# A change to a kernel

A Trainium2 kernel in raw Bass. Each change is traced through the code before it is run; then its result is given, and at the end why.

## The inputs

The reference program's inputs, by name, type and shape:

~~~text
x: float32 [4, 256, 256]
ctx_1024: float32 [4, 256, 128]
L0_xattn_in_proj_w: float32 [256, 128]
L0_xattn_conv_w: float32 [256, 1, 4]
L0_xattn_conv_b: float32 [256]
L0_xattn_x_proj_w: float32 [40, 256]
L0_xattn_dt_proj_w: float32 [256, 8]
L0_xattn_dt_proj_b: float32 [256]
L0_xattn_A_log: float32 [256, 16]
L0_xattn_D: float32 [256]
L0_ffn_router_w: float32 [64, 256]
L0_ffn_w_gate: float32 [64, 128, 256]
L0_ffn_w_up: float32 [64, 128, 256]
L0_ffn_w_down: float32 [64, 256, 128]
~~~

## The kernel

This version passes the check below. Parts that the changes do not touch are left out, as marked.

~~~python
from contextlib import ExitStack
import numpy as np
import concourse.bass as bass
from concourse import mybir
F32 = mybir.dt.float32
BF16 = mybir.dt.bfloat16
U32 = mybir.dt.uint32
U16 = mybir.dt.uint16
ALU = mybir.AluOpType
ACT = mybir.ActivationFunctionType
AX_X = mybir.AxisListType.X
P = 128
NB, L, DM, DI = 4, 256, 128, 256
H = 256
NS, KC, R = 16, 4, 8
E, TOPK, I = 64, 8, 128
C2 = DI // P
T = NB * L
NT = T // P
HN = NS // 2
STEPS = NB * C2 * 2
SPB = C2 * 2
LN_EPS = 1e-5
C_FIRST = (0, 0, 0, 3, NS // 2)
C_GROUPS = (0, 1, 3, 6, NS // 2)
DVE_FIRST = 2
DVE_SOFT = 2
CONV_BANK = (4, 7, 6, 5)
XDBL_BANK = (6, 7, 6, 7)
DT_BANK = (5, 6, 6, 6)
CAP = 192
HALF = CAP // 2
ROW = H + E + 1
SLOTS = E * CAP
OVER = SLOTS + E * T
KEY = 1 << 17
SPARE = T
WROW = 2 * C2 * I + H
RING = 8
def pool_states(s):
    return HN if s < DVE_FIRST else 6 if s < SPB + 2 else 5
def consts():
    one = 0x3F80
    sel = np.zeros((96, 2 * NS, P), np.uint16)
    for j in range(2 * NS):
        for part in range(3):
            sel[32 * part + j, j, :] = one
    ones = np.full((P, P), one, np.uint16)
    tri = np.triu(ones, 1)
    e = np.arange(E)
    over = np.broadcast_to((SLOTS + (T - CAP) * e).astype(np.float32), (P, C2, E))
    base = np.broadcast_to((KEY - CAP * e).astype(np.float32), (P, C2, E))
    return {
        "c_sel": sel.reshape(96, -1),
        "c_tri": np.concatenate([tri, ones], 1),
        "c_ident": np.eye(P, dtype=np.float32),
        "c_place": np.ascontiguousarray(np.stack([over, base], 1).reshape(P, -1)),
    }
def program(nc, d, out):
    with ExitStack() as ctx:
        def sb(name, shape, dt=F32):
            return ctx.enter_context(nc.sbuf_tensor(name, shape, dt))
        def sem(name):
            return ctx.enter_context(nc.semaphore(name))
        ps = ctx.enter_context(nc.psum_tensor("ps", [P, 8, 512], F32))
        ps_b = [ps[:, 2 * q:2 * q + 2, :].rearrange("p a f -> p (a f)") for q in range(2)]
        ps_c, ps_y, ps_prep, ps_post = (ps[:, k, :] for k in (4, 5, 6, 7))
        def c_bank(b, g):
            return ps_prep if b >= 1 and g % 2 else ps_c
        slots = nc.dram_tensor("slots", (OVER, ROW), F32, kind="Internal").ap()
        sums = [nc.dram_tensor(f"sums{q}", (T + CAP, H), F32, kind="Internal").ap() for q in range(2)]
        sel = sb("sel", [96, 2 * NS, P], BF16)
        tri = sb("tri", [P, 2, P], BF16)
        ident = sb("ident", [P, P])
        place = sb("place", [P, 2, C2 * E])
        ctx_pad = sb("ctx_pad", [P, NB, L + KC - 1])
        in_proj = sb("in_proj", [P, C2, DM])
        vecs = sb("vecs", [P, C2, KC + 3 + NS])
        xp_w = sb("xp_w", [P, C2, 104])
        dt_w = sb("dt_w", [104, DI])
        rt_w = sb("rt_w", [P, C2, E])
        scaled = sb("scaled", [P, C2, KC, DM])
        conv_w = sb("conv_w", [P, C2, KC, P])
        d_diag = sb("d_diag", [P, C2, P])
        a_exp = sb("a_exp", [P, C2, NS])
        a_neg = sb("a_neg", [P, C2, NS])
        x_sb = sb("x_sb", [P, NT, H])
        x2 = sb("x2", [P, NT, H])
        rows = sb("rows", [P, NT, ROW])
        hT = sb("hT", [P, C2, L])
        fill = sb("fill", [HALF, 2, ROW])
# ... lines 92 to 101 left out
        du = sb("du", [P, 2, C2, L])
        dA = sb("dA", [P, 2, HN, L])
        dBu = sb("dBu", [P, HN, L])
        hs = sb("hs", [P, 2, HN, L])
        c_sb = sb("c_sb", [P, 2, NS, L])
        st = sb("st", [P, NT, 6])
# ... lines 108 to 143 left out
        TH = T // 2
        hT_all = c_sb[:].rearrange("p a n l -> p (a n l)")[:, 0:C2 * T].rearrange("p (c t) -> p c t", c=C2)
        sg_all = c_sb[:].rearrange("p a n l -> p (a n l)")[:, C2 * T:C2 * T + T].rearrange("p (q t) -> p q t", q=2)
        mid_all = c_sb[:].rearrange("p a n l -> p (a n l)")[:, C2 * T + T:C2 * T + 2 * T].rearrange(
            "p (q t) -> p q t", q=2)
        w_tok = sb("w_tok", [P, 2, NT])
        back = [dA[:, q].rearrange("p n l -> p (n l)").rearrange("p (s t h) -> p s t h", s=2, h=H)
                for q in range(2)]
        s_ctx, s_small, s_const, s_x = (sem(n) for n in ("s_ctx", "s_small", "s_const", "s_x"))
        s_router = sem("s_router")
        fill_made, fill_done = sem("fill_made"), sem("fill_done")
        id_made = sem("id_made")
        diag_ready = sem("diag_ready")
        edges = sem("edges")
        dve_seq = sem("dve_seq")
        scaled_ready, taps_ready, conv_w_ready = sem("scaled_ready"), sem("taps_ready"), sem("conv_w_ready")
        act_seq, a_ready, s_ident = sem("act_seq"), sem("a_ready"), sem("s_ident")
        xc_ready, u_ready = sem("xc_ready"), sem("u_ready")
        xdbl_ready, low_ready, bc_ready, dtv_ready = (
            sem(n) for n in ("xdbl_ready", "low_ready", "bc_ready", "dtv_ready"))
        act_soft, soft_used, soft_ready, pool_seq, dt_ready = (
            sem(n) for n in ("act_soft", "soft_used", "soft_ready", "pool_seq", "dt_ready"))
        dA_ready, scan_done = sem("dA_ready"), sem("scan_done")
        b_ready, b_used, c_ready, c_copied = sem("b_ready"), sem("b_used"), sem("c_ready"), sem("c_copied")
        hc_pool, hc_dve, y_added = sem("hc_pool"), sem("hc_dve"), sem("y_added")
        z_stats, gz_ready = sem("z_stats"), sem("gz_ready")
        e1_ready = sem("e1_ready")
        z_var, z_root, x2_var, x2_root = (
            sem(n) for n in ("z_var", "z_root", "x2_var", "x2_root"))
        yg_ready, yT_ready, x2_stats, h_ready, hT_psum, hT_ready, logits_ready = (
            sem(n) for n in ("yg_ready", "yT_ready", "x2_stats", "h_ready", "hT_psum", "hT_ready", "logits_ready"))
        max_ready, ex_ready, mask_ready, rank_ready, rank_used, place_ready = (
            sem(n) for n in ("max_ready", "ex_ready", "mask_ready", "rank_ready", "rank_used", "place_ready"))
        ticked = sem("ticked")
        weights_ready = sem("weights_ready")
        sent = sem("sent")
        count_ready, flag_ready = sem("count_ready"), sem("flag_ready")
        w_loaded = [sem(f"w_loaded{i}") for i in range(RING)]
        xs_loaded = [sem(f"xs_loaded{i}") for i in range(RING)]
        added = [sem(f"added{i}") for i in range(RING)]
        xT_psum, xT_ready, gu_ready, sg_ready, mid_ready, y_ready, y_scaled, ws_ready = (
            sem(n) for n in ("xT_psum", "xT_ready", "gu_ready", "sg_ready", "mid_ready", "y_ready", "y_scaled", "ws_ready"))
        s_back, total_ready, s_out = [sem(f"s_back{i}") for i in range(2)], sem("total_ready"), sem("s_out")
        dn_w = [sem(f"dn_w{i}") for i in range(2)]
        dn_tp, dn_t, dn_wt, dn_g, dn_s, dn_m, dn_y, dn_acc = (
            sem(n) for n in ("dn_tp", "dn_t", "dn_wt", "dn_g", "dn_s", "dn_m", "dn_y", "dn_acc"))
        CB, DTB, DD, AL = KC, KC + 1, KC + 2, KC + 3
# ... lines 191 to 194 left out
        def step_of(s):
            return s // SPB, (s // 2) % C2, s % 2
        block = ctx.enter_context(nc.Block())
        @block.sync
        def _(sp):
# ... lines 200 to 227 left out
                def load_dense(e, i):
                    if not isinstance(e, int):
                        sp.wait_ge(dn_y, 2 * e - 2)
                    sp.dma_start(w_ring[:, i, :], expert_w[bass.ds(e, 1)].rearrange("e p w -> (e p) w")
                                 ).then_inc(dn_w[i], 16)
# ... lines 233 to 240 left out
            with sp.Else():
                sp.wait_ge(sent, 16 * NT * TOPK)
                def load(e, i, g):
                    if g is not None:
                        sp.wait_ge(y_ready, e - RING + 1)
                        sp.dma_start(w_ring[:, i, :], expert_w[bass.ds(e, 1)].rearrange("e p w -> (e p) w")
                                     ).then_inc(w_loaded[i], 16)
                        sp.wait_ge(added[i], 32 * g)
                    src = slot_view[bass.ds(e, 1)] if g is not None else slot_view[e:e + 1]
                    sp.dma_start(xs[:, i, :, :], src.rearrange("e p j f -> (e p) j f")).then_inc(xs_loaded[i], 16)
                for i in range(RING):
                    load(i, i, None)
                with sp.Fori(1, E // RING) as g:
                    for i in range(RING):
                        load(g * RING + i, i, g)
                for i in range(RING):
                    sp.wait_ge(added[i], 32 * (E // RING))
                for q in range(2):
                    for s in range(2):
                        src = sums[s][q * (T // 2):(q + 1) * (T // 2), :].rearrange("(t p) h -> p t h", p=P)
                        sp.dma_start(back[q][:, s], src).then_inc(s_back[q], 16)
                for q in range(2):
                    sp.wait_ge(total_ready, q + 1)
                    sp.dma_start(out_rows[:, q * (NT // 2):(q + 1) * (NT // 2), :],
                                 x2[:, q * (NT // 2):(q + 1) * (NT // 2), :]).then_inc(s_out, 16)
                sp.wait_ge(s_out, 32)
        @block.tensor
        def _(pe):
            def bank_of(b):
                return ps[:, CONV_BANK[b], :]
            def prep_x(b, c):
                if b == 2 and c == 0:
                    pe.wait_ge(bc_ready, 1)
                    pe.wait_ge(low_ready, 1)
                if b == 3 and c == 0:
                    pe.wait_ge(soft_used, 1)
                for k in range(KC):
                    mm = pe.matmul(bank_of(b)[:, c * L:(c + 1) * L], conv_w[:, c, k, :],
                                   ctx_pad[:, b, k:k + L], start=(k == 0), stop=(k == KC - 1))
                mm.then_inc(xc_ready, 1)
            def prep_bc(b):
                pe.wait_ge(u_ready, b + 1)
                if b == 0:
                    pe.wait_ge(s_const, 16 * 3)
                if b == 3:
                    pe.wait_ge(bc_ready, 2)
                    pe.wait_ge(low_ready, 2)
                o = ps[0:104, XDBL_BANK[b], 0:L]
                for c in range(C2):
                    mm = pe.matmul(o, xp_w[:, c, :], u[:, b, c, :], start=(c == 0), stop=(c == C2 - 1))
                mm.then_inc(xdbl_ready, 1)
            def prep_dt(b):
                if b == 0:
                    pe.wait_ge(low_ready, 1)
                elif b == 1:
                    pe.wait_ge(low_ready, 3)
                    pe.wait_ge(bc_ready, 3)
                else:
                    pe.wait_ge(c_copied, b * HN)
                o = ps[:, DT_BANK[b], :]
                for c in range(C2):
                    mm = pe.matmul(o[:, c * L:(c + 1) * L], dt_w[96:96 + R, c * P:(c + 1) * P],
                                   dt_low[96:96 + R, b, :], start=True, stop=True)
                mm.then_inc(dtv_ready, 1)
            def spread_b(s, q):
                b, c, h = step_of(s)
                pe.wait_ge(bc_ready, b + 1)
                if s >= 1:
                    pe.wait_ge(b_used, 2 * (s - 1) + q + 1)
                for k in range(4):
                    mm = pe.matmul(ps_b[q][:, k * L:(k + 1) * L], sel[:, h * HN + 4 * q + k, :],
                                   bc[:, b, :], start=True, stop=True)
                mm.then_inc(b_ready, 1)
            def spread_c(b, n0, n1):
                for g in range(n0, n1):
                    pe.wait_ge(bc_ready, b + 1)
                    if b == 0 and g >= 1:
                        pe.wait_ge(c_copied, g)
                    elif b >= 1:
                        pe.wait_ge(c_copied, b * HN + max(g - 1, 0))
                        if g == 1:
                            pe.wait_ge(soft_used, b + 1)
                    for k in range(2):
                        mm = pe.matmul(c_bank(b, g)[:, k * L:(k + 1) * L], sel[:, NS + 2 * g + k, :],
                                       bc[:, b, :], start=True, stop=True)
                    mm.then_inc(c_ready, 1)
            def add_states(s, half):
                b, c, h = step_of(s)
                if half == 0:
                    if s == 0:
                        pe.wait_ge(u_ready, 4)
                        pe.wait_ge(diag_ready, 1)
                    if c == 0 and h == 0 and b >= 1:
                        pe.wait_ge(yg_ready, b)
                    if h == 0:
                        pe.matmul(ps_y[:, c * L:(c + 1) * L], d_diag[:, c, :], u[:, b, c, :], start=True, stop=False)
                    pe.wait_ge(hc_pool, s + 1)
                    if s >= DVE_FIRST:
                        pe.wait_ge(hc_dve, s + 1 - DVE_FIRST)
                for n in range(half * HN // 2, (half + 1) * HN // 2):
                    mm = pe.matmul(ps_y[:, c * L:(c + 1) * L], ident[:], hs[:, s % 2, n, :],
                                   start=False, stop=(h == 1 and n == HN - 1))
                if half == 1:
                    mm.then_inc(y_added, 1)
            def turn_y(b):
                pe.wait_ge(yg_ready, b + 1)
                if b >= 1:
                    pe.wait_ge(rank_used, b)
                else:
                    pe.wait_ge(low_ready, 4)
                    pe.wait_ge(bc_ready, 4)
                for c in range(C2):
                    for lc in range(C2):
                        mm = pe.transpose(ps_post[:, lc * H + c * P:lc * H + (c + 1) * P],
                                          yg[:, c, lc * P:(lc + 1) * P], ident[:])
                mm.then_inc(yT_ready, 1)
            def turn_h(b):
                pe.wait_ge(h_ready, b + 1)
                for lc in range(C2):
                    for c in range(C2):
                        mm = pe.transpose(ps_post[:, c * L + lc * P:c * L + (lc + 1) * P],
                                          rows[:, 2 * b + lc, c * P:(c + 1) * P], ident[:])
                mm.then_inc(hT_psum, 1)
            def router(b):
                pe.wait_ge(hT_ready, b + 1)
                if b == 0:
                    pe.wait_ge(s_router, 16 * 3)
                for lc in range(C2):
                    for c in range(C2):
                        mm = pe.matmul(ps_post[:, lc * E:(lc + 1) * E],
                                       hT[:, c, lc * P:(lc + 1) * P], rt_w[:, c, :],
                                       start=(c == 0), stop=(c == C2 - 1))
                mm.then_inc(logits_ready, 1)
            def ranks(b):
                pe.wait_ge(mask_ready, b + 1)
                strict, ones = tri[:, 0, :], tri[:, 1, :]
                for lc in range(C2):
                    o = ps_post[:, 256 + lc * E:256 + (lc + 1) * E]
                    pe.matmul(o, strict, mask[:, lc, :], start=True, stop=False)
                    mm = pe.matmul(o, ones, seen[:], start=False, stop=(lc == 0))
                    if lc:
                        mm = pe.matmul(o, ones, mask[:, 0, :], start=False, stop=True)
                mm.then_inc(rank_ready, 1)
            pe.wait_ge(scaled_ready, 2)
            pe.wait_ge(s_ident, 16)
            for c in range(C2):
                for k in range(KC):
                    mm = pe.transpose(ps[:, 6 + c, k * P:(k + 1) * P], scaled[:, c, k, :], ident[:])
                mm.then_inc(taps_ready, 1)
            pe.wait_ge(conv_w_ready, 2)
            pe.wait_ge(s_ctx, 16)
            for c in range(C2):
                prep_x(0, c)
            prep_bc(0)
            prep_dt(0)
            spread_b(0, 0)
            spread_b(0, 1)
            spread_c(0, 0, 1)
            prep_x(1, 0)
            spread_c(0, 1, 2)
            prep_x(1, 1)
            prep_x(2, 0)
            spread_c(0, 2, 3)
            prep_x(2, 1)
            for s in range(STEPS):
                b, c, h = step_of(s)
                k = s % SPB
                groups = C_FIRST if b == 0 else C_GROUPS
                if b >= 1 and k == 1:
                    turn_y(b - 1)
                if s == 1:
                    spread_c(0, 5, 6)
                if s == 2:
                    prep_bc(3)
                if s >= 1:
                    add_states(s - 1, 0)
                if s == 1:
                    spread_c(0, 6, 7)
                if b >= 1 and k == 2:
                    turn_h(b - 1)
                if s + 1 < STEPS:
                    spread_b(s + 1, 0)
                if b >= 1 and k == 2:
                    router(b - 1)
                if s >= 1:
                    add_states(s - 1, 1)
                if s == 1:
                    spread_c(0, 7, 8)
                if s + 1 < STEPS:
                    spread_b(s + 1, 1)
                if s == 0:
                    spread_c(0, 3, 4)
                    prep_x(3, 0)
                    prep_x(3, 1)
                    spread_c(0, 4, 5)
                if s == 1:
                    prep_bc(1)
                    prep_bc(2)
                if (s == 2 or b >= 1 and k == 0) and b + 1 < NB:
                    prep_dt(b + 1)
                if b >= 1 and k == 3:
                    ranks(b - 1)
                if b + 1 < NB:
                    spread_c(b + 1, groups[k], groups[k + 1])
            for half in range(2):
                add_states(STEPS - 1, half)
            turn_y(NB - 1)
            turn_h(NB - 1)
            router(NB - 1)
            ranks(NB - 1)
            pe.wait_ge(place_ready, NB)
            pe.matmul(ps_post[:, 0:E], tri[:, 1, :], seen[:], start=True, stop=True).then_inc(count_ready, 1)
            def turn(e, i, g):
                pe.wait_ge(xs_loaded[i], 16 * (g + 1))
                if not (isinstance(e, int) and e < 2):
                    pe.wait_ge(xT_ready, e - 1)
                for j in range(2):
                    for c in range(C2):
                        mm = pe.transpose(ps[:, i % 2, c * CAP + j * HALF:c * CAP + (j + 1) * HALF],
                                          xs[:, i, j, c * P:(c + 1) * P], ident[0:HALF, 0:HALF])
                mm.then_inc(xT_psum, 1)
            def gate_up(e, i, g):
                pe.wait_ge(w_loaded[i], 16 * (g + 1))
                pe.wait_ge(xT_ready, e + 1)
                if not (isinstance(e, int) and e < 2):
                    pe.wait_ge(mid_ready, e - 1)
                for m in range(2):
                    for c in range(C2):
                        w = w_ring[:, i, (m * C2 + c) * I:(m * C2 + c + 1) * I]
                        mm = pe.matmul(ps[:, 2 + i % 2, m * 256:m * 256 + CAP], w, xT[:, i % 2, c, :],
                                       start=(c == 0), stop=(c == C2 - 1))
                mm.then_inc(gu_ready, 1)
            def down(e, i, g):
                pe.wait_ge(mid_ready, e + 1)
                if not (isinstance(e, int) and e < 2):
                    pe.wait_ge(y_scaled, e - 1)
                for j in range(2):
                    mm = pe.matmul(ps[0:HALF, 4 + i % 2, j * H:(j + 1) * H],
                                   mid[:, i % 2, j * HALF:(j + 1) * HALF], w_ring[:, i, 2 * C2 * I:WROW],
                                   start=True, stop=True)
                mm.then_inc(y_ready, 1)
# ... lines 482 to 516 left out
            with pe.Else():
# ... lines 518 to 523 left out
                with pe.Fori(1, E // RING) as g:
                    for i in range(RING):
                        e = g * RING + i
                        turn(e, i, g)
                        gate_up(e - 1, (i - 1) % RING, g if i >= 1 else g - 1)
                        down(e - 2, (i - 2) % RING, g if i >= 2 else g - 1)
                gate_up(E - 1, RING - 1, E // RING - 1)
                down(E - 2, RING - 2, E // RING - 1)
                down(E - 1, RING - 1, E // RING - 1)
        @block.scalar
        def _(act):
            def copy_c(b, n0, n1):
                for g in range(n0, n1):
                    if g == 0 and b >= 2:
                        act.wait_ge(hc_pool, SPB * (b - 1))
                        act.wait_ge(hc_dve, SPB * (b - 1) - DVE_FIRST)
                    act.wait_ge(c_ready, b * HN + g + 1)
                    act.activation(c_sb[:, b % 2, 2 * g:2 * g + 2, :].rearrange("p n l -> p (n l)"),
                                   c_bank(b, g), ACT.Copy).then_inc(c_copied, 1)
            def silu_u(b):
                act.wait_ge(xc_ready, C2 * (b + 1))
                for c in range(C2):
                    last = act.activation(u[:, b, c, :], ps[:, CONV_BANK[b], c * L:(c + 1) * L], ACT.Silu,
                                          bias=vecs[:, c, CB:CB + 1])
                last.then_inc(u_ready, 1)
            def silu_z(b):
                if b == 0:
                    act.wait_ge(z_stats, 1)
                for c in range(C2):
                    t = 2 * b + c
                    last = act.activation(gz[:, b, c, :], x_sb[:, t, :], ACT.Silu, bias=nmr[:, t, :],
                                          scale=rstd[:, t, :])
                last.then_inc(gz_ready, 1)
            def prep_low(b):
                act.wait_ge(xdbl_ready, b + 1)
                act.activation(dt_low[96:96 + R, b, :], ps[96:96 + R, XDBL_BANK[b], 0:L],
                               ACT.Copy).then_inc(low_ready, 1)
            def prep_soft(b):
# ... lines 562 to 569 left out
                for c in range(C2):
                    last = act.activation(dt_pos[:, c, :], src[:, c * L:(c + 1) * L], ACT.Relu,
                                          bias=vecs[:, c, DTB:DTB + 1])
                last.then_inc(soft_used, 1)
                act.wait_ge(act_soft, 2 * b + 1)
                act.activation(dt_e[:], dt_abs[:], ACT.Exp, scale=-1.0).then_inc(act_soft, 1)
                act.wait_ge(act_soft, 2 * b + 2)
                act.activation(dt_ln[:], dt_e[:], ACT.Ln, bias=1.0).then_inc(soft_ready, 1)
            def decay(s, n0=0, n1=HN):
                b, c, h = step_of(s)
                act.wait_ge(dt_ready, 2 * b + 1)
                if s == 0:
                    act.wait_ge(edges, 1)
                    act.wait_ge(a_ready, 1)
                if s >= 2:
                    act.wait_ge(scan_done, s - 1)
                for n in range(n0, n1):
                    last = act.activation(dA[:, s % 2, n, 1:L], dt[:, b % 2, c, 1:L], ACT.Exp,
                                          scale=a_neg[:, c, h * HN + n:h * HN + n + 1])
                if n1 == HN:
                    last.then_inc(dA_ready, 1)
            def root(var, rstd, ready, done, b):
                act.wait_ge(ready, b + 1)
                act.activation(rstd[:], var[:], ACT.Ln).then_inc(done, 1)
                act.wait_ge(done, 2 * b + 1)
                act.activation(rstd[:], rstd[:], ACT.Exp, scale=-0.5).then_inc(done, 1)
            def norm_h(b):
                act.wait_ge(x2_stats, b + 1)
                for lc in range(C2):
                    last = act.activation(rows[:, 2 * b + lc, 0:H], x2[:, 2 * b + lc, :], ACT.Identity,
                                          bias=nmr2[:, lc, :], scale=rstd2[:, lc, :])
                last.then_inc(h_ready, 1)
            def copy_hT(b):
                act.wait_ge(hT_psum, b + 1)
                act.activation(hT[:], ps_post.rearrange("p (c l) -> p c l", c=C2),
                               ACT.Copy).then_inc(hT_ready, 1)
            def exp_router(b):
                act.wait_ge(max_ready, b + 1)
                for lc in range(C2):
                    last = act.activation(ex[:, lc, :], ps_post[:, lc * E:(lc + 1) * E], ACT.Exp,
                                          bias=neg_max[:, lc:lc + 1], accum_out=ex_sum[:, lc:lc + 1])
                last.then_inc(ex_ready, 1)
            act.preload_act_table_set("silu_and_others")
            for c in range(C2):
                act.wait_ge(taps_ready, c + 1)
                act.activation(conv_w[:, c].rearrange("p k m -> p (k m)"), ps[:, 6 + c, :],
                               ACT.Copy).then_inc(conv_w_ready, 1)
            silu_u(0)
            prep_low(0)
            act.preload_act_table_set("natural_log_exp_and_others")
            act.wait_ge(s_small, 32)
            act.activation(a_exp[:], vecs[:, :, AL:AL + NS], ACT.Exp).then_inc(act_seq, 1)
            act.wait_ge(act_seq, 1)
            act.activation(a_neg[:], a_exp[:], ACT.Copy, scale=-1.0).then_inc(a_ready, 1)
            prep_soft(0)
            root(var, rstd, z_var, z_root, 0)
            copy_c(0, 0, 2)
            decay(0)
            copy_c(0, 2, 3)
            decay(1)
            copy_c(0, 3, 4)
            decay(2)
            decay(3)
            act.preload_act_table_set("silu_and_others")
            silu_u(1)
            silu_u(2)
            silu_u(3)
            prep_low(1)
            prep_low(2)
            silu_z(0)
            silu_z(1)
            silu_z(2)
            prep_low(3)
            silu_z(3)
            act.preload_act_table_set("natural_log_exp_and_others")
            for s in range(2, STEPS):
                b, c, h = step_of(s)
                k = s % SPB
                groups = C_FIRST if b == 0 else C_GROUPS
                if b >= 1 and k == 3:
                    exp_router(b - 1)
                if b >= 1 and k == 2:
                    norm_h(b - 1)
                if 3 <= s < STEPS - 1:
                    decay(s + 1, 0, HN // 2)
                if b >= 1 and k == 2:
                    copy_hT(b - 1)
                if 3 <= s < STEPS - 1:
                    decay(s + 1, HN // 2, HN)
                if b >= 1 and k == 1:
                    root(var2, rstd2, x2_var, x2_root, b - 1)
                if (s == 2 or b >= 1 and k == 0) and b + 1 < NB:
                    prep_soft(b + 1)
                if b + 1 < NB:
                    copy_c(b + 1, groups[k], groups[k + 1])
            root(var2, rstd2, x2_var, x2_root, NB - 1)
            norm_h(NB - 1)
            copy_hT(NB - 1)
            exp_router(NB - 1)
            def silu_gate(e, i, g):
                act.wait_ge(gu_ready, e + 1)
                if not (isinstance(e, int) and e < 2):
                    act.wait_ge(mid_ready, e - 1)
                act.activation(sg[:, i % 2, :], ps[:, 2 + i % 2, 0:CAP], ACT.Silu).then_inc(sg_ready, 1)
            def scale_y(e, i, g):
                act.wait_ge(y_ready, e + 1)
                act.wait_ge(ws_ready, e + 1)
                if not (isinstance(g, int) and g == 0):
                    act.wait_ge(added[i], 32 * g)
                for j in range(2):
                    last = act.activation(y_sb[:, i, j, :], ps[0:HALF, 4 + i % 2, j * H:(j + 1) * H],
                                          ACT.Copy, scale=w_slot[:, i, j:j + 1])
                last.then_inc(y_scaled, 1)
# ... lines 683 to 685 left out
                def dense_silu(e):
                    for q in range(2):
                        act.wait_ge(dn_g, 2 * e + q + 1)
                        if not (isinstance(e, int) and e == 0):
                            act.wait_ge(dn_m, 2 * e + q - 1)
                        act.activation(sg_all[:, q, :], ps[:, 2 * q, :], ACT.Silu).then_inc(dn_s, 1)
# ... lines 692 to 694 left out
            with act.Else():
# ... lines 696 to 699 left out
                with act.Fori(1, E // RING) as g:
                    for i in range(RING):
                        e = g * RING + i
                        silu_gate(e, i, g)
                        scale_y(e - 1, (i - 1) % RING, g if i >= 1 else g - 1)
                scale_y(E - 1, RING - 1, E // RING - 1)
        @block.gpsimd
        def _(pool):
            pool.iota(fill[:, :, ROW - 1].bitcast(U32), [[1, 2]], base=SPARE, channel_multiplier=2).then_inc(fill_made, 1)
            pool.iota(rows[:, :, ROW - 1].bitcast(U32), [[P, NT]], base=0, channel_multiplier=1).then_inc(id_made, 1)
            def soft(b, half):
                mine = b - DVE_SOFT
                if half == 0:
                    pool.wait_ge(soft_ready, b + 1)
                    pool.wait_ge(e1_ready, mine + 1)
                    pool.tensor_tensor(dt_t[:], dt_e[:], dt_t[:], ALU.subtract).then_inc(pool_seq, 1)
                    pool.wait_ge(pool_seq, 2 * mine + 1)
                    pool.tensor_tensor(dt_t[:], dt_ln[:], dt_t[:], ALU.add).then_inc(pool_seq, 1)
                else:
                    pool.wait_ge(pool_seq, 2 * mine + 2)
                    pool.wait_ge(scan_done, SPB * (b - 1))
                    pool.tensor_tensor(dt[:, b % 2], dt_pos[:], dt_t[:], ALU.add).then_inc(dt_ready, 1)
                    pool.wait_ge(dt_ready, 2 * b + 1)
                    pool.tensor_tensor(du[:, b % 2], dt[:, b % 2], u[:, b], ALU.mult).then_inc(dt_ready, 1)
            def times_c(s):
                b, c, h = step_of(s)
                pool.wait_ge(scan_done, s + 1)
                pool.wait_ge(c_copied, b * HN + (h + 1) * HN // 2)
                n = pool_states(s)
                a = hs[:, s % 2, HN - n:HN, :]
                pool.tensor_tensor(a, a, c_sb[:, b % 2, (h + 1) * HN - n:(h + 1) * HN, :],
                                   ALU.mult).then_inc(hc_pool, 1)
            def send(b, lo, hi):
                if lo == 0:
                    pool.wait_ge(place_ready, b + 1)
                    pool.wait_ge(weights_ready, b + 1)
                    if b == 0:
                        pool.wait_ge(fill_done, 16 * 6)
                        pool.wait_ge(id_made, 2)
                for k in range(lo, hi):
                    t = 2 * b + k // TOPK
                    pool.indirect_dma_start(
                        slots, bass.IndirectOffsetOnAxis(slot_of[:, t, k % TOPK:k % TOPK + 1], 0),
                        rows[:, t, :], None).then_inc(sent, 16)
            pool.memset(tick[:], 0.0).then_inc(id_made, 1)
            for s in range(STEPS):
                b, c, h = step_of(s)
                k = s % SPB
                times_c(s)
                if k in (1, 2) and DVE_SOFT <= b + 1 < NB:
                    soft(b + 1, k - 1)
                if b >= 2:
                    send(b - 2, 4 * k, 4 * k + 4)
# ... lines 753 to 779 left out
        def _(dve):
            seq = [0]
            def link(ins):
                ins.then_inc(dve_seq, 1)
                seq[0] += 1
                dve.wait_ge(dve_seq, seq[0])
            def one_plus(b):
                dve.wait_ge(act_soft, 2 * b + 2)
                if b >= 1:
                    dve.wait_ge(dt_ready, 2 * b)
                return dve.tensor_scalar(dt_t[:], dt_e[:], 1.0, -1.0, ALU.add, ALU.add)
            def soft(b):
                link(one_plus(b))
                link(dve.tensor_tensor(dt_t[:], dt_e[:], dt_t[:], ALU.subtract))
                dve.wait_ge(soft_ready, b + 1)
                link(dve.tensor_tensor(dt_t[:], dt_ln[:], dt_t[:], ALU.add))
                dve.tensor_tensor(dt[:, b], dt_pos[:], dt_t[:], ALU.add).then_inc(dt_ready, 1)
                dve.wait_ge(dt_ready, 2 * b + 1)
                dve.tensor_tensor(du[:, b], dt[:, b], u[:, b], ALU.mult).then_inc(dt_ready, 1)
            def prep_parts(b):
                dve.wait_ge(xdbl_ready, b + 1)
                s = bc[:, b, :]
                src = ps[0:96, XDBL_BANK[b], 0:L]
                link(dve.tensor_copy(s, src))
                link(dve.tensor_tensor(bc_rest[:], src, s, ALU.subtract))
                dve.tensor_copy(s[32:64], bc_rest[32:64])
                link(dve.tensor_copy(s[64:96], bc_rest[64:96]))
                dve.tensor_tensor(s[64:96], bc_rest[64:96], s[64:96], ALU.subtract).then_inc(bc_ready, 1)
            def stats(src, st, mv, var):
                for c in range(src.shape[1]):
                    ins = dve.bn_stats(st[:, c, :], src[:, c, :])
                link(ins)
                for c in range(src.shape[1]):
                    ins = dve.bn_aggr(mv[:, c, :], st[:, c, :])
                link(ins)
                return dve.tensor_scalar(var[:], mv[:, :, 1:2], LN_EPS, None, ALU.add)
            def scales(mv, var, rstd, newton, nmr):
                link(dve.tensor_tensor(newton[:], rstd[:], rstd[:], ALU.mult))
                link(dve.tensor_tensor(newton[:], newton[:], var[:], ALU.mult))
                link(dve.tensor_scalar(newton[:], newton[:], -0.5, 1.5, ALU.mult, ALU.add))
                link(dve.tensor_tensor(rstd[:], rstd[:], newton[:], ALU.mult))
                return dve.scalar_tensor_tensor(nmr[:], mv[:, :, 0:1], -1.0, rstd[:], ALU.mult, ALU.mult)
            def step_inputs(s):
                b, c, h = step_of(s)
                dve.wait_ge(dt_ready, 2 * b + 2)
                for q in range(2):
                    dve.wait_ge(b_ready, 2 * s + q + 1)
                    ins = dve.tensor_tensor(
                        dBu[:, 4 * q:4 * q + 4, :], ps_b[q].rearrange("p (n l) -> p n l", n=4),
                        du[:, b % 2, c, :].unsqueeze(1).to_broadcast([P, 4, L]), ALU.mult)
                    ins.then_inc(b_used, 1)
            def scan_step(s):
                dve.wait_ge(b_used, 2 * s + 2)
                dve.wait_ge(dA_ready, s + 1)
                if s >= 2:
                    dve.wait_ge(y_added, s - 1)
                dve.tensor_tensor_scan(
                    hs[:, s % 2].rearrange("p n l -> p (n l)"), dA[:, s % 2].rearrange("p n l -> p (n l)"),
                    dBu[:].rearrange("p n l -> p (n l)"), 0.0, ALU.mult, ALU.add).then_inc(scan_done, 1)
            def copy_c(g):
                dve.wait_ge(c_ready, g + 1)
                dve.tensor_copy(c_sb[:, 0, 2 * g:2 * g + 2, :].rearrange("p n l -> p (n l)"),
                                ps_c).then_inc(c_copied, 1)
            def times_c(s):
                b, c, h = step_of(s)
                dve.wait_ge(scan_done, s + 1)
                dve.wait_ge(c_copied, b * HN + (h + 1) * HN // 2)
                n = pool_states(s)
                a = hs[:, s % 2, 0:HN - n, :]
                dve.tensor_tensor(a, a, c_sb[:, b % 2, h * HN:(h + 1) * HN - n, :],
                                  ALU.mult).then_inc(hc_dve, 1)
            def gated(b):
                dve.wait_ge(y_added, SPB * (b + 1))
                dve.wait_ge(gz_ready, b + 1)
                dve.tensor_tensor(yg[:], ps_y.rearrange("p (c l) -> p c l", c=C2), gz[:, b],
                                  ALU.mult).then_inc(yg_ready, 1)
            def residual(b):
                dve.wait_ge(yT_ready, b + 1)
                tiles = x2[:, 2 * b:2 * b + 2, :]
                link(dve.tensor_tensor(tiles, ps_post.rearrange("p (t h) -> p t h", h=H),
                                       x_sb[:, 2 * b:2 * b + 2, :], ALU.add))
                if b >= 1:
                    dve.wait_ge(h_ready, b)
                stats(tiles, st2, mv2, var2).then_inc(x2_var, 1)
            def x2_scales(b):
                dve.wait_ge(x2_root, 2 * b + 2)
                scales(mv2, var2, rstd2, newton2, nmr2).then_inc(x2_stats, 1)
            def router_max(b):
                dve.wait_ge(logits_ready, b + 1)
                if b >= 1:
                    dve.wait_ge(ex_ready, b)
                dve.tensor_reduce(neg_max[:], ps_post[:, 0:C2 * E].rearrange("p (t e) -> p t e", e=E), AX_X,
                                  ALU.max, negate=True).then_inc(max_ready, 1)
            def choose(b):
                dve.wait_ge(ex_ready, b + 1)
                for t in range(C2):
                    ins = dve.max(top[:, t, :], ex[:, t, :])
                link(ins)
                for t in range(C2):
                    ins = dve.match_replace(rest[:, t, :], top[:, t, :], ex[:, t, :], -1.0)
                link(ins)
                if b >= 1:
                    dve.wait_ge(rank_ready, b)
                dve.tensor_scalar(mask[:], rest[:], 0.0, None, ALU.is_lt).then_inc(mask_ready, 1)
                link(dve.reciprocal(inv_sum[:], ex_sum[:]))
                dve.wait_ge(mask_ready, b + 1)
                for t in range(C2):
                    ins = dve.scalar_tensor_tensor(rows[:, 2 * b + t, H:H + E], ex[:, t, :], inv_sum[:, t:t + 1],
                                                   mask[:, t, :], ALU.mult, ALU.mult)
                ins.then_inc(weights_ready, 1)
            def places(b):
# ... lines 891 to 898 left out
                for t in range(C2):
                    ins = dve.max(key_top[:, t, :], r_key[:, t * E:(t + 1) * E])
                link(ins)
                for t in range(C2):
# ... lines 903 to 908 left out
            dve.wait_ge(s_small, 32)
            for c in range(C2):
                for k in range(KC):
                    ins = dve.tensor_scalar(scaled[:, c, k, :], in_proj[:, c, :], vecs[:, c, k:k + 1], None,
                                            ALU.mult)
                ins.then_inc(scaled_ready, 1)
            dve.wait_ge(s_ident, 16)
            for c in range(C2):
                ins = dve.tensor_scalar(d_diag[:, c, :], ident[:], vecs[:, c, DD:DD + 1], None, ALU.mult)
            ins.then_inc(diag_ready, 1)
            dve.wait_ge(s_x, 16)
            stats(x_sb[:], st, mv, var).then_inc(z_var, 1)
            prep_parts(0)
            soft(0)
            for s in range(STEPS):
                b, c, h = step_of(s)
                k = s % SPB
                step_inputs(s)
                if b >= 1 and k == 1:
                    residual(b - 1)
                if b >= 1 and k == 3:
                    choose(b - 1)
                if s == 3:
                    soft(1)
                if k == 1 and DVE_SOFT <= b + 1 < NB:
                    one_plus(b + 1).then_inc(e1_ready, 1)
                scan_step(s)
                if s >= DVE_FIRST:
                    times_c(s)
                if s == 0:
                    dve.wait_ge(z_root, 2)
                    scales(mv, var, rstd, newton, nmr).then_inc(z_stats, 1)
                if s == 1:
                    for g in range(HN // 2, HN):
                        copy_c(g)
                    prep_parts(1)
                    prep_parts(2)
                if s == 2:
                    prep_parts(3)
                if b >= 1 and k == 0:
                    gated(b - 1)
                if b >= 1 and k == 1:
                    x2_scales(b - 1)
                if b >= 1 and k == 2:
                    router_max(b - 1)
                if b >= 1 and k == 3:
                    places(b - 1)
            gated(NB - 1)
            residual(NB - 1)
            x2_scales(NB - 1)
            router_max(NB - 1)
            choose(NB - 1)
            places(NB - 1)
            dve.wait_ge(count_ready, 1)
            link(dve.tensor_reduce(count[:], ps_post[:, 0:E], AX_X, ALU.max))
            dve.tensor_scalar(flag[:], count[:], float(CAP), None, ALU.is_gt).then_inc(flag_ready, 1)
            def copy_rows(e, i, g):
                dve.wait_ge(xT_psum, e + 1)
                if not (isinstance(e, int) and e < 2):
                    dve.wait_ge(gu_ready, e - 1)
                dve.tensor_copy(xT[:, i % 2], ps[:, i % 2, 0:C2 * CAP].rearrange("p (c s) -> p c s", c=C2)
                                ).then_inc(xT_ready, 1)
                col = xs[:, i, :, bass.ds(H + e, 1)].rearrange("p j o -> p (j o)")
                if not (isinstance(g, int) and g == 0):
                    dve.wait_ge(y_scaled, e - RING + 1)
                dve.tensor_copy(w_slot[:, i, :], col).then_inc(ws_ready, 1)
            def middle(e, i, g):
                dve.wait_ge(sg_ready, e + 1)
                if not (isinstance(e, int) and e < 2):
                    dve.wait_ge(y_ready, e - 1)
                dve.tensor_tensor(mid[:, i % 2, :], sg[:, i % 2, :], ps[:, 2 + i % 2, 256:256 + CAP],
                                  ALU.mult).then_inc(mid_ready, 1)
# ... lines 981 to 1015 left out
            with dve.Else():
# ... lines 1017 to 1020 left out
                with dve.Fori(1, E // RING) as g:
                    for i in range(RING):
                        e = g * RING + i
                        copy_rows(e, i, g)
                        middle(e - 1, (i - 1) % RING, g if i >= 1 else g - 1)
                middle(E - 1, RING - 1, E // RING - 1)
                for q in range(2):
# ... lines 1028 to 1031 left out
def layout(inputs):
# ... lines 1033 to 1052 left out
    d.update(consts())
    return {k: np.ascontiguousarray(v) for k, v in d.items()}
def kernel(**inputs):
    import concourse.bacc as _bacc
    from concourse.bass_utils import run_bass_kernel_spmd as _run
    nc = _bacc.Bacc("TRN2", target_bir_lowering=False, num_devices=1)
    arrays, aps = {}, {}
    for name, v in layout(inputs).items():
        arrays[f"in_{name}"] = v
        aps[name] = nc.dram_tensor(f"in_{name}", v.shape, mybir.dt.from_np(v.dtype), kind="ExternalInput").ap()
    out = nc.dram_tensor("out_0", (NB, L, H), F32, kind="ExternalOutput").ap()
    program(nc, aps, out)
    r = _run(nc, [arrays], core_ids=[0])
    return r.results[0]["out_0"]
~~~

## The check

Each version is built for the chip and then run in the instruction-level simulator with its race detector on. The run must end, and the outputs must be finite and agree with the reference within bounds. A version can fail by a data race, a semaphore race, a deadlock, NaN or inf, wrong values, a read of memory that it has not written, or a refusal by the build. The simulator fills memory that was never written with NaN and refuses most reads of bytes that still belong to an earlier tile.

## Change 1, to the kernel above

~~~diff
--- before.py
+++ after.py
@@ -25,7 +25,7 @@
 C_GROUPS = (0, 1, 3, 6, NS // 2)
 DVE_FIRST = 2
 DVE_SOFT = 2
-CONV_BANK = (4, 7, 6, 5)
+CONV_BANK = (4, 7, 6, 4)
 XDBL_BANK = (6, 7, 6, 7)
 DT_BANK = (5, 6, 6, 6)
 CAP = 192
@@ -38,7 +38,7 @@
 WROW = 2 * C2 * I + H
 RING = 8
 def pool_states(s):
-    return HN if s < DVE_FIRST else 6 if s < SPB + 2 else 5
+    return HN if s < DVE_FIRST else 6 if s < SPB + 2 else 4
 def consts():
     one = 0x3F80
     sel = np.zeros((96, 2 * NS, P), np.uint16)
@@ -66,7 +66,7 @@
         ps_b = [ps[:, 2 * q:2 * q + 2, :].rearrange("p a f -> p (a f)") for q in range(2)]
         ps_c, ps_y, ps_prep, ps_post = (ps[:, k, :] for k in (4, 5, 6, 7))
         def c_bank(b, g):
-            return ps_prep if b >= 1 and g % 2 else ps_c
+            return (ps_prep if b >= 1 else ps_y) if g % 2 else ps_c
         slots = nc.dram_tensor("slots", (OVER, ROW), F32, kind="Internal").ap()
         sums = [nc.dram_tensor(f"sums{q}", (T + CAP, H), F32, kind="Internal").ap() for q in range(2)]
         sel = sb("sel", [96, 2 * NS, P], BF16)
@@ -273,7 +273,7 @@
                     pe.wait_ge(bc_ready, 1)
                     pe.wait_ge(low_ready, 1)
                 if b == 3 and c == 0:
-                    pe.wait_ge(soft_used, 1)
+                    pe.wait_ge(c_copied, HN)
                 for k in range(KC):
                     mm = pe.matmul(bank_of(b)[:, c * L:(c + 1) * L], conv_w[:, c, k, :],
                                    ctx_pad[:, b, k:k + L], start=(k == 0), stop=(k == KC - 1))
@@ -314,10 +314,15 @@
             def spread_c(b, n0, n1):
                 for g in range(n0, n1):
                     pe.wait_ge(bc_ready, b + 1)
-                    if b == 0 and g >= 1:
-                        pe.wait_ge(c_copied, g)
+                    if b == 0:
+                        if g == 1:
+                            pe.wait_ge(soft_used, 1)
+                        if g >= 2:
+                            pe.wait_ge(c_copied, g - 1)
                     elif b >= 1:
                         pe.wait_ge(c_copied, b * HN + max(g - 1, 0))
+                        if b == 1 and g == 0:
+                            pe.wait_ge(u_ready, NB)
                         if g == 1:
                             pe.wait_ge(soft_used, b + 1)
                     for k in range(2):
@@ -328,7 +333,7 @@
                 b, c, h = step_of(s)
                 if half == 0:
                     if s == 0:
-                        pe.wait_ge(u_ready, 4)
+                        pe.wait_ge(c_copied, HN)
                         pe.wait_ge(diag_ready, 1)
                     if c == 0 and h == 0 and b >= 1:
                         pe.wait_ge(yg_ready, b)
@@ -399,8 +404,8 @@
             prep_x(1, 0)
             spread_c(0, 1, 2)
             prep_x(1, 1)
+            spread_c(0, 2, 4)
             prep_x(2, 0)
-            spread_c(0, 2, 3)
             prep_x(2, 1)
             for s in range(STEPS):
                 b, c, h = step_of(s)
@@ -409,37 +414,32 @@
                 if b >= 1 and k == 1:
                     turn_y(b - 1)
                 if s == 1:
-                    spread_c(0, 5, 6)
-                if s == 2:
-                    prep_bc(3)
+                    spread_c(0, 6, 8)
                 if s >= 1:
                     add_states(s - 1, 0)
-                if s == 1:
-                    spread_c(0, 6, 7)
-                if b >= 1 and k == 2:
-                    turn_h(b - 1)
                 if s + 1 < STEPS:
                     spread_b(s + 1, 0)
                 if b >= 1 and k == 2:
-                    router(b - 1)
+                    turn_h(b - 1)
                 if s >= 1:
                     add_states(s - 1, 1)
-                if s == 1:
-                    spread_c(0, 7, 8)
                 if s + 1 < STEPS:
                     spread_b(s + 1, 1)
+                if b >= 1 and k == 2:
+                    router(b - 1)
+                if b >= 1 and k == 3:
+                    ranks(b - 1)
                 if s == 0:
-                    spread_c(0, 3, 4)
-                    prep_x(3, 0)
-                    prep_x(3, 1)
-                    spread_c(0, 4, 5)
+                    spread_c(0, 4, 6)
                 if s == 1:
                     prep_bc(1)
                     prep_bc(2)
+                    prep_x(3, 0)
+                    prep_x(3, 1)
                 if (s == 2 or b >= 1 and k == 0) and b + 1 < NB:
                     prep_dt(b + 1)
-                if b >= 1 and k == 3:
-                    ranks(b - 1)
+                if s == 2:
+                    prep_bc(3)
                 if b + 1 < NB:
                     spread_c(b + 1, groups[k], groups[k + 1])
             for half in range(2):
@@ -633,21 +633,19 @@
             act.preload_act_table_set("silu_and_others")
             silu_u(1)
             silu_u(2)
-            silu_u(3)
             prep_low(1)
             prep_low(2)
             silu_z(0)
             silu_z(1)
             silu_z(2)
+            silu_z(3)
+            silu_u(3)
             prep_low(3)
-            silu_z(3)
             act.preload_act_table_set("natural_log_exp_and_others")
             for s in range(2, STEPS):
                 b, c, h = step_of(s)
                 k = s % SPB
                 groups = C_FIRST if b == 0 else C_GROUPS
-                if b >= 1 and k == 3:
-                    exp_router(b - 1)
                 if b >= 1 and k == 2:
                     norm_h(b - 1)
                 if 3 <= s < STEPS - 1:
@@ -656,6 +654,8 @@
                     copy_hT(b - 1)
                 if 3 <= s < STEPS - 1:
                     decay(s + 1, HN // 2, HN)
+                if b >= 1 and k == 2:
+                    exp_router(b - 1)
                 if b >= 1 and k == 1:
                     root(var2, rstd2, x2_var, x2_root, b - 1)
                 if (s == 2 or b >= 1 and k == 0) and b + 1 < NB:
@@ -928,8 +928,6 @@
                     residual(b - 1)
                 if b >= 1 and k == 3:
                     choose(b - 1)
-                if s == 3:
-                    soft(1)
                 if k == 1 and DVE_SOFT <= b + 1 < NB:
                     one_plus(b + 1).then_inc(e1_ready, 1)
                 scan_step(s)
@@ -941,10 +939,12 @@
                 if s == 1:
                     for g in range(HN // 2, HN):
                         copy_c(g)
+                if s == 2:
                     prep_parts(1)
                     prep_parts(2)
-                if s == 2:
+                if s == 3:
                     prep_parts(3)
+                    soft(1)
                 if b >= 1 and k == 0:
                     gated(b - 1)
                 if b >= 1 and k == 1:
~~~

### Trace

1. The diff, in order.
- `CONV_BANK[3]` moves from bank 5 to bank 4.
- `pool_states` returns 4 instead of 5 from step 6 on, so `hs` and `c_sb` split 4/4.
- `c_bank(0, odd g)` becomes `ps_y` (bank 5); even groups stay in bank 4.
- `prep_x(3, 0)` waits on `c_copied` HN=8 instead of `soft_used`.
- `spread_c` for b=0: g=1 waits `soft_used` 1; g>=2 waits `c_copied` g-1. For b=1, g=0 gains `u_ready` 4.
- `add_states(0, 0)` waits `c_copied` 8 instead of `u_ready` 4.
- The PE order of `spread_c(0, ..)`, `prep_x(2/3)`, `prep_bc(3)`, `turn_h`, `router` and `ranks` moves.
- ScalarE: `silu_u(3)` goes after `silu_z(3)`; `exp_router` moves from k=3 to k=2.
- VectorE: `prep_parts(1)` and `(2)` move to s=2, `prep_parts(3)` and `soft(1)` to the tail of s=3.

2. `CONV_BANK[3]` = 4. Can `prep_x(3)` overwrite C groups still in bank 4? It now sits at s=1 behind `c_copied` 8, that is, after all eight copies of batch 0. `silu_u(3)` reads the bank and raises `u_ready` to 4; the next writer, `spread_c(1, 0, ..)`, has `if b == 1 and g == 0: pe.wait_ge(u_ready, NB)`. Bank 4 is closed on both sides here.

3. `pool_states` = 4. VectorE `times_c` takes `hs[:, s % 2, 0:4]` with `c_sb[.., h*8 : (h+1)*8-4]`; GpSimd takes `4:8` with `(h+1)*8-4 : (h+1)*8`. For h=1 these are 8:12 and 12:16. The halves are disjoint, and shapes agree. `add_states` waits for `hc_pool` and `hc_dve` both.

4. `c_bank` for b=0. The groups run 0:bank 4, 1:bank 5, 2:4, 3:5, 4:4, 5:5, 6:4, 7:5. Bank 5 earlier held `DT_BANK[0]`. Is it free at g=1? `soft_used` 1 comes from the last Relu over it in `prep_soft(0)`; part of `prep_soft` is left out, but what ScalarE does afterwards with bank 5 is printed as copies. The PE wait stands before the g=1 matmul.

5. Who copies each group? ScalarE's `copy_c` reads `c_bank(b, g)`; it runs `copy_c(0, 0, 2)`, `(0, 2, 3)`, `(0, 3, 4)`, so groups 0 to 3 follow the new banks. Groups 4 to 7 belong to VectorE at s=1: `for g in range(HN // 2, HN): copy_c(g)`. That function is not in the diff:
`dve.wait_ge(c_ready, g + 1)`
`dve.tensor_copy(c_sb[:, 0, 2 * g:2 * g + 2, :]..., ps_c).then_inc(c_copied, 1)`.
It reads `ps_c`, bank 4, for every g. Does that agree with the writer? For g=4 and g=6, yes. For g=5 and g=7 the matmuls write bank 5 and the copy reads bank 4.

6. The orders for g=5 and g=6, with values. PE at s=0 issues `spread_c(0, 4, 6)`: g=4 waits `c_copied` 3 and writes bank 4; g=5 waits `c_copied` 4 and writes bank 5; `c_ready` reaches 6. At s=1 PE issues `spread_c(0, 6, 8)`: g=6 waits `c_copied` 5, then writes bank 4.
VectorE: `copy_c(4)` completes and raises `c_copied` to 5. `copy_c(5)` waits `c_ready` 6, already met, and reads all 512 columns of bank 4. PE's g=6 is released by that same 5. No wait orders the read by `copy_c(5)` before the write of g=6: the read would raise `c_copied` to 6, and g=6 asks only for 5. Nor does `copy_c(5)` wait for `c_ready` 7. Both touch bank 4 on all partitions. Under the old banks PE waited `c_copied` 6 for g=6, which covered it. The Trainium skill's PSUM page says a TensorE write and a VectorE read of one bank and quadrant at the same time raise a collision and are not arbitrated. This is an unordered pair on every schedule, released by the same event.

7. g=7: PE waits `c_copied` 6 and writes bank 5; `copy_c(7)` waits `c_ready` 8 and reads bank 4, which holds group 6 by then. It is ordered, but `c_sb` states 14 and 15 of batch 0 get the rows of states 12 and 13. States 10 and 11 get group 4, group 6, or a mix. `times_c(1)` and `times_c(3)` multiply by them, so y of batch 0 would be wrong as well.

8. Could a deadlock come before this point? VectorE reaches `copy_c(4)` after `scan_step(1)`: it needs `b_ready` 4, from `spread_b(1, 0/1)` at PE s=0, and `dA_ready` 2, from `decay(1)`. ScalarE before `decay(1)` needs `c_ready` 3, from `spread_c(0, 2, 4)`, whose g=3 waits `c_copied` 2. `spread_b(1, q)` waits `b_used` from step 0. PE's `spread_c(0, 4, 6)` needs `c_copied` 4, from ScalarE's `copy_c(0, 3, 4)` after `decay(1)`, with no scan in between. `prep_x(2)` waits `bc_ready` 1 and `low_ready` 1, both met. So the pair is reached.

9. Later waits, briefly. `add_states(0, 0)` at PE s=1 needs `c_copied` 8 after `spread_c(0, 6, 8)`, reachable. `prep_bc(1)` and `(2)` need `u_ready` 3, given after `decay(3)`, which waits `scan_done` 2. `silu_u(3)` needs `xc_ready` 8 from PE s=1. `prep_dt(1)` at s=2 needs `bc_ready` 3 from VectorE s=2 and `low_ready` 3; `prep_bc(3)` follows and feeds `prep_low(3)`. `soft(1)` at the tail of s=3 needs `soft_ready` 2, from ScalarE s=2, and releases `decay(4)`. No cycle appears.

10. Router reordering: `exp_router(b-1)` at k=2 needs `max_ready`, from VectorE after `scan_step` at k=2, fed by `router` at PE k=2. `decay(s+1)` precedes it on ScalarE. `ranks` at k=3 waits `mask_ready`, raised by `choose` after `ex_ready`, so its columns 256 on are written after the Exp reads. That closes.

11. Weighing. The mismatch between `c_bank` and VectorE's fixed `ps_c` gives two effects: an unordered read and write of bank 4 (`copy_c(5)` against group 6), and wrong C rows for batch 0. The unordered pair is met first, at s=1, before any output exists, and holds on every schedule. The forecast is a data race on PSUM bank 4, with wrong values as second choice.

Verdict before the run: it fails with a data race (chance of passing: 3 in 100).

### Result

The version failed with a semaphore race.

~~~text
SemaphoreRace: DVE (I-2548) increments semaphore 133:c_copied from 4 to 5 and is not ordered after PE (I-387)'s wait for it >= 4, which can be met by Activation (I-1472) (incremented it to 4) and also by this update: on hardware the wait may pass after either.
~~~

## Trying a fix

The message says that DVE's increment of `c_copied` from 4 to 5 can meet PE's wait for 4, as Activation's can. That wait is `spread_c`'s new `g - 1` at g=5. Group 4 now asks only for 3 and raises `c_ready` to 5, so VectorE's `copy_c(4)` may finish before ScalarE's copy of group 3. The count 4 then lets group 5 overwrite bank 5 during that copy. The former wait `g` ordered the two copiers. A repair must put VectorE's first increment after ScalarE's fourth. Waiting for `HN // 2` before VectorE's loop does this; restoring `g` on PE would undo the alternating banks. Step 5's separate fault, `copy_c` reading `ps_c` for groups 5 and 7, needs `c_bank(0, g)`.

~~~diff
--- before.py
+++ after.py
@@ -840,5 +840,5 @@
                 dve.wait_ge(c_ready, g + 1)
                 dve.tensor_copy(c_sb[:, 0, 2 * g:2 * g + 2, :].rearrange("p n l -> p (n l)"),
-                                ps_c).then_inc(c_copied, 1)
+                                c_bank(0, g)).then_inc(c_copied, 1)
             def times_c(s):
                 b, c, h = step_of(s)
@@ -938,4 +938,5 @@
                     scales(mv, var, rstd, newton, nmr).then_inc(z_stats, 1)
                 if s == 1:
+                    dve.wait_ge(c_copied, HN // 2)
                     for g in range(HN // 2, HN):
                         copy_c(g)
~~~

VectorE's increments 5 to 8 now follow all four of ScalarE's, so each PE wait names particular copies. Groups 6 and 7 then reuse banks 4 and 5 after copies 4 and 5, and VectorE reads the bank written. ScalarE's fourth copy needs `decay(1)` and group 3, neither behind VectorE's loop, so no cycle is added. The remaining risk is a second fault in the moved preparation or router work, part of which rests on left-out lines. Chance of passing: 85 in 100.

The patched version passed the check.

The run confirms the two hunks together, neither alone; the patched version was not run on a chip. The patch cures the fault. It gives up the overlap of ScalarE's copy of group 3 with VectorE's of group 4. The cause's "restoring `g` on PE would undo the alternating banks" is false: the banks would still alternate, and only the overlap of one group's matmuls with the previous group's copy would go. Raising only the wait at g=4 to 4 is another place to mend the race. "A repair must put VectorE's first increment after ScalarE's fourth" holds only while both engines count on `c_copied` and waits on it ask for 4: a semaphore for each copier would need no such order.

## Why change 1 failed

The rule, as the message states it: a wait must not be satisfiable by a different increment that is unordered with it. An increment that the wait did not count is safe when it is ordered after the wait, or after the increments that the wait counted.

Before the change, PE asked for all four ScalarE counts before it issued group 4, so every VectorE increment came after them.

Steps 5 to 7 show a second fault with its own rule: a copy must read the bank that its group was written to, and a bank's next writer must wait for that copy.

A chip could be harmed: an early pass lets PE write bank 5 under ScalarE's read, which the Trainium skill's PSUM page calls a collision. VectorE's scan before `copy_c(4)` makes that timing unlikely but does not order it.

The trace in hindsight. Step 6 went wrong. It wrote "g=5 waits `c_copied` 4" and "`copy_c(4)` completes and raises `c_copied` to 5", assuming that the fourth increment was always ScalarE's. ScalarE's `copy_c(b, n0, n1)` and VectorE's `copy_c(g)` both print `.then_inc(c_copied, 1)`, and g=4 asks only for 3. That was enough to find the race.

Step 11 then ranked the bank 4 pair first, although the g=5 wait precedes g=6 in PE order. The bank 4 fault in steps 5 to 7 is supported by the code but was not reported; the patched version lacks it, since `copy_c` there reads `c_bank(0, g)`.

Step 8 makes the same assumption: it says that `c_copied` 4 comes "from ScalarE's `copy_c(0, 3, 4)`", while VectorE's `copy_c(4)` can also supply the fourth count.

To carry over. When a wait on a semaphore that more than one engine increments is loosened, look again at every wait on that semaphore. List the increments that can then arrive before each wait passes, and check that each one that the wait does not count is ordered after the wait or after the increments that it counts.
